# A change to a kernel

A Trainium2 kernel in raw Bass. Each change is traced through the code before it is run; then its result is given, and at the end why.

## The inputs

From the reference program:

~~~python
kernel_name = 'mk_gnn_ffn_d2_gnn_r16_70a71f'
~~~

The reference program's inputs, by name, type and shape:

~~~text
x: float32 [6250, 256]
src: int32 [100000]
dst: int32 [100000]
edge_attr_64: float32 [100000, 64]
L0_gnn_u: float32 [64, 128]
L0_gnn_W1: float32 [448, 512]
L0_gnn_b1: float32 [512]
L0_gnn_W2: float32 [512, 256]
L0_gnn_b2: float32 [256]
L0_ffn_Wr: float32 [256, 8]
L0_ffn_br: float32 [8]
L0_ffn_W1: float32 [8, 256, 512]
L0_ffn_b1: float32 [8, 512]
L0_ffn_W2: float32 [8, 512, 256]
L0_ffn_b2: float32 [8, 256]
L0_ffn_gamma: float32 [256]
L0_ffn_beta: float32 [256]
L1_gnn_W: float32 [256, 256]
L1_ffn_gate_w: float32 [256, 8]
L1_ffn_gate_b: float32 [8]
L1_ffn_w1: float32 [8, 256, 1024]
L1_ffn_b1: float32 [8, 1024]
L1_ffn_w2: float32 [8, 1024, 256]
L1_ffn_b2: float32 [8, 256]
~~~

## The kernel

This version passes the check below. Parts that the changes do not touch are left out, as marked.

~~~python
import concourse.bass as bass
from concourse import mybir
from contextlib import ExitStack
NODES, EDGES, D, DE, DG = 6250, 100000, 256, 64, 128
P = 125
T, ET = NODES // P, EDGES // P
GT = 2
G, N = T // GT, GT * P
EB = 10
B = ET // EB
K = 5
HID0, HID1, HID2 = 512, 512, 1024
E, CAP = 8, 977
SLOTS = 1000
# ... lines 15 to 20 stand in the diff
EPS = 1e-5
FMAX = 3.4028234663852886e38
class Steps:
    def __init__(self, sem=None):
        self.sem, self.base, self.k = sem, 0, 0
    def up(self):
        self.k += 1
# ... lines 28 to 47 stand in the diff
    ctx = ExitStack()
    with ctx:
        def sb(name, shape, dt=f32):
            return ctx.enter_context(nc.sbuf_tensor(name, shape, dt))
        def sem(name):
            return ctx.enter_context(nc.semaphore(name))
        def dram(name, rows, cols):
# ... lines 55 to 60 stand in the diff
        x = sb("x", [P, T, D])
# ... lines 62 to 68 stand in the diff
        yb = sb("yb", [P, 2, GT, D])
        wk = sb("wk", [P, 2, GT, D])
# ... lines 71 to 74 left out
        ident = sb("ident", [128, 128])
        before = sb("before", [P, P])
# ... lines 77 to 97 left out
        neg_half = sb("neg_half", [P, T])
        stat = sb("stat", [P, 2, GT, 6])
        mv = sb("mv", [P, 2, GT, 2])
        var = sb("var", [P, 2, GT])
        rstd = sb("rstd", [P, 2, GT])
        stat2 = sb("stat2", [P, 2, GT, 6])
# ... lines 104 to 109 stand in the diff
        deg = sb("deg", [P, T])
        has = sb("has", [P, T])
        dis = sb("dis", [P, T])
        biasA = sb("biasA", [128, 4])
# ... lines 114 to 131 left out
        ps = ctx.enter_context(nc.psum_tensor("ps", [128, 8, 512], f32))
# ... lines 133 to 153 left out
        w_at = mid[0:P, 1600:1600 + MB * EB]
        t_at = mid[0:P, 2450:2450 + MB * EB]
        step_i = mid[0:P, 3300:3300 + MB * EB]
        step_ii = hits_i = mid[0:P, 8400:8400 + MB * EB].bitcast(i32)
# ... lines 158 to 175 stand in the diff
        onto = mid[0:P, 5120:5120 + 2 * EB * P].rearrange("p (s t q) -> p s t q", s=2, t=EB)
        off = mid[0:P, 7620:7620 + EB * P].rearrange("p (t q) -> p t q", t=EB)
        tab = mid[0:P, 0:2 * K * GT * D].rearrange("p (s k t d) -> p s k t d", s=2, k=K, t=GT)
        xn3 = big[0:P, 0:T * XW].rearrange("p (t d) -> p t d", t=T)
# ... lines 180 to 189 left out
        x_in = a["x"].rearrange("(t p) d -> p t d", p=P)
# ... lines 191 to 194 left out
        es_v = [t[0:NODES, :].rearrange("(t p) d -> p t d", p=P) for t in edge_sum]
        sx_v = slot_x[0:E * SLOTS, :].rearrange("(e p t) d -> e p t d", e=E, t=ST)
        sy_v = slot_y[0:E * SLOTS, :].rearrange("(e p t) d -> e p t d", e=E, t=ST)
        s_dve, s_pool, s_act = sem("dve_steps"), sem("pool_steps"), sem("act_steps")
        s_raw, s_x, s_wA, s_cst, s_wB, s_b2r = sem("raw_ends_in"), sem("x_in"), sem("wA_in"), sem("small_in"), sem("wB_in"), sem("b2rows_in")
        s_zero, s_zeroed, s_ztab = sem("zeros_set"), sem("scratch_zeroed"), sem("tables_zeroed")
        s_iota, s_const = sem("iotas_set"), sem("constants_set")
        s_rawf, s_rawT, s_ends = sem("ends_as_float"), sem("ends_transposed"), sem("ends_in_columns")
        s_row, s_va = [sem(f"edge_rows_in{i}") for i in range(2)], [sem(f"edge_attr_in{i}") for i in range(2)]
# ... lines 204 to 213 stand in the diff
        s_wb, s_wbc, s_wBs = sem("router_w_in_psum"), sem("router_w_set"), sem("wB2_scaled")
# ... lines 215 to 224 left out
        s_mt = [sem(f"msg_scattered{k}") for k in range(K)]
# ... lines 226 to 239 left out
        def _(sp):
# ... lines 241 to 243 left out
            def load_block(b, s=None):
                s = b % 2 if s is None else s
                if not (isinstance(b, int) and b < 2):
                    sp.wait_ge(s_emm, b - 1)
# ... lines 248 to 267 stand in the diff
                sp.dma_start(wB1[:, :, k * HID1:(k + 1) * HID1],
# ... lines 269 to 275 left out
            def store_h(g, s=None):
                s = g % 2 if s is None else s
                sp.wait_ge(s_hrow, g + 1)
                sp.dma_start(h_v[:, bass.ds(g * GT, GT), :], hb[:, s]).then_inc(s_hw[s], 16)
            in_turns(sp, steps, store_h, G, 2, 3, 2)
            def load_dst(b, s=None):
                s = b % 2 if s is None else s
                if isinstance(b, int) and b < 2:
                    sp.wait_ge(s_t2, G)
# ... lines 285 to 316 left out
            def expert_io(e, s=None):
# ... lines 318 to 322 left out
                if not (isinstance(e, int) and e >= E - 2):
                    load_expert(e + 2, s0)
            in_turns(sp, steps, expert_io, E, 2, 2, 2)
            for c in range(T // EB):
                sp.wait_ge(s_fin, c + 1)
                sp.dma_start(out_v[:, c * EB:(c + 1) * EB, :], x[:, c * EB:(c + 1) * EB, :]).then_inc(s_out, 16)
            sp.wait_ge(s_out, 16 * (T // EB))
            sp.wait_ge(s_zeroed, 16 * 17)
        @block.scalar
        def _(act):
            steps = Steps()
            act.wait_ge(s_zero, 1)
            z = hT[0:P, 0, :, :].rearrange("p m n -> p (m n)")
# ... lines 336 to 342 stand in the diff
                act.dma_start(b1A[:, :], a["L0_gnn_b1"].rearrange("(c p) -> p c", p=128)).then_inc(s_cst, 16)
# ... lines 344 to 348 left out
            act.dma_start(beta[:, :], row("L0_ffn_beta")).then_inc(s_cst, 16)
# ... lines 350 to 360 stand in the diff
                    for k in range(K):
                        act.wait_ge(s_tab[k], 16 * EB // K * (b - 1))
# ... lines 363 to 369 stand in the diff
                i_ = act.activation(biasA[:, m:m + 1], ps[:, 7, m:m + 1], ACT.Identity, bias=b1A[:, m:m + 1])
            i_.then_inc(s_bAset, 1)
            act.wait_ge(s_bAset, 1)
# ... lines 373 to 380 stand in the diff
                    i_ = act.activation(xnT[:, c, bass.ds(g * N, N)], ps[:, 7, c * N:(c + 1) * N], ACT.Copy,
                                        accum_out=msum[:, c, bass.ds(g, 1)])
                i_.then_inc(s_t1e, 1)
            def mlp(g, s=None):
# ... lines 385 to 399 stand in the diff
            act.activation(rt[:, 2, :], rt[:, 1, :], ACT.Exp, accum_out=rt[:, 9, 0:1]).then_inc(s_e1x, 1)
# ... lines 401 to 409 left out
            def h_copy(g, s, turns):
                act.wait_ge(s_t2, g + 1)
                act.activation(xTg[:, s], ps[:, s, 0:2 * N].rearrange("p (c n) -> p c n", c=2), ACT.Copy).then_inc(s_t2e, 1)
                act.wait_ge(s_hm, g + 1)
                if not (isinstance(turns, int) and turns == 0):
                    act.wait_ge(s_hw[s], turns * 16)
# ... lines 416 to 418 left out
            def ffn0(g, s, turns):
                fixed = isinstance(g, int)
# ... lines 421 to 476 left out
            def expert(e, es=None):
                fixed = isinstance(e, int)
# ... lines 479 to 500 left out
        def _(pool):
# ... lines 502 to 523 left out
            pool.wait_ge(s_pool, steps.value())
            nc.gpsimd.iota(step_ii, [[1, MB * EB]], base=0, channel_multiplier=0).then_inc(s_pool, steps.up())
            nc.gpsimd.iota(iota_i[:, 0:8], [[100, 8]], base=0, channel_multiplier=1).then_inc(s_pool, steps.up())
            for k in range(EB - 1):
                nc.gpsimd.memset(pow2[:, k:k + 1], float(1 << k)).then_inc(s_pool, steps.up())
            for k in range(2):
                nc.gpsimd.memset(va[:, k, :, DE:DC], 1.0).then_inc(s_pool, steps.up())
            pool.wait_ge(s_pool, steps.value())
            nc.gpsimd.tensor_copy(tile_no[:, :], iota_i[:, 0:8]).then_inc(s_pool, steps.up())
            pool.wait_ge(s_pool, steps.value())
            nc.gpsimd.memset(iota_i[:, :], 0).then_inc(s_const, 1)
            pool.wait_ge(s_ztab, 16 * 3 * K)
            def edge_scatter(b, s=None):
                s = b % 2 if s is None else s
                pool.wait_ge(s_ecp, b + 1)
                for i in range(EB):
                    k = i % K
                    if not (isinstance(b, int) and b == 0 and i < K):
                        pool.wait_ge(s_tab[k], b * (16 * EB // K) + 16 * (i // K))
# ... lines 543 to 564 stand in the diff
                root(s_v2, s_r2, g + 1, rstd2[:, s, :], var2[:, s, :])
            in_turns(pool, steps, ffn0_roots, G, 2, 3, 2)
            pool.wait_ge(s_hw[0], 16 * ((G + 1) // 2))
            pool.wait_ge(s_hw[1], 16 * (G // 2))
# ... lines 569 to 616 left out
        def _(dve):
# ... lines 618 to 620 left out
            def settle(c=st):
                dve.wait_ge(c.sem, c.value())
            def settle_fixed():
                settle()
                dve.nop(nofuse=True)
# ... lines 626 to 639 left out
            for sign, op, bound in ((-1.0, ALU.is_lt, 0.0), (1.0, ALU.is_ge, float(P))):
# ... lines 641 to 643 left out
                v.scalar_tensor_tensor(lo, hl_w, -float(P), lo, ALU.mult, ALU.add).then_inc(s_dve, st.up())
                settle()
            def rows_to_add(s, col, rows, done, c=st):
                v.tensor_tensor(SL, S[:, s], not_first[:, :].unsqueeze(1).to_broadcast([P, EB, P]), ALU.mult).then_inc(c.sem, c.up())
                v.tensor_scalar(away[:, s], col, -1.0, spare[:, 0:1], ALU.mult, ALU.add).then_inc(c.sem, c.up())
# ... lines 649 to 651 left out
                v.tensor_tensor(dup[:, s], dup[:, s], away[:, s], ALU.mult).then_inc(c.sem, c.up())
                settle(c)
                v.tensor_tensor(rows, dup[:, s], col, ALU.add).then_inc(done, 1)
            def by_turns(body, total, c, first_turn=0):
                body(total[0], 0, total[0] // 2 + 1)
                had = c.value()
                body(total[0] + 1, 1, total[0] // 2 + 1)
                per, start = c.value() - had, c.value()
                with dve.Fori(total[0] // 2 + 1, total[1] // 2) as i:
                    for s in range(2):
                        c.base, c.k = start + (i * 2 + s - 2 - total[0]) * per, 0
# ... lines 663 to 670 stand in the diff
                col = src_f[:, bass.ds(b * EB, EB)]
                v.tensor_tensor(S[:, s], rowb[:, s], col.unsqueeze(2).to_broadcast([P, EB, P]), ALU.is_equal).then_inc(s_dve, st.up())
                if counts:
                    two = bass.ds(b * (2 * EB), 2 * EB)
                    v.tensor_tensor(ohh[:, s], hi_iota[:, :].unsqueeze(1).to_broadcast([P, 2 * EB, T]),
                                    hi[:, two].unsqueeze(2).to_broadcast([P, 2 * EB, T]), ALU.is_equal).then_inc(s_dve, st.up())
                    v.tensor_tensor(ohl[:, s], lo_iota[:, :].unsqueeze(1).to_broadcast([P, 2 * EB, P]),
# ... lines 678 to 684 stand in the diff
            v.tensor_scalar(has[:, :], cnt[:, :], 0.0, None, ALU.is_gt).then_inc(s_dve, st.up())
            v.tensor_scalar(deg[:, :], cnt[:, :], 1.0, None, ALU.max).then_inc(s_deg, 1)
# ... lines 687 to 691 left out
            v.tensor_scalar(walk_i[:, :], walk[:, 1:2], 1.0 / P, None, ALU.mult).then_inc(s_dve, st.up())
# ... lines 693 to 695 left out
            v.scalar_tensor_tensor(walk[:, 3:4], walk[:, 2:3], -float(P), walk[:, 1:2], ALU.mult, ALU.add).then_inc(s_dve, st.up())
            settle()
            for sign, op, bound in ((-1.0, ALU.is_lt, 0.0), (1.0, ALU.is_ge, float(P))):
                v.tensor_scalar(walk[:, 4:5], walk[:, 3:4], bound, sign, op, ALU.mult).then_inc(s_dve, st.up())
# ... lines 700 to 704 left out
            v.tensor_tensor(walk[:, 5:6], walk[:, 2:3], n_iota[0:T, 0:1], ALU.add).then_inc(s_dve, st.up())
# ... lines 706 to 717 stand in the diff
            at = w_at[0:1, :].rearrange("a (b k) -> a b k", k=EB)
            ws = hits[1][0:1, 0:MB * (EB - 1)].rearrange("a (b k) -> a b k", k=EB - 1)
            v.tensor_tensor(ws, at[:, :, 1:EB], at[:, :, 0:EB - 1], ALU.subtract).then_inc(s_dve, st.up())
            settle()
            v.tensor_tensor(ws, ws, pow2[:, :].unsqueeze(1).to_broadcast([1, MB, EB - 1]), ALU.mult).then_inc(s_dve, st.up())
            settle()
# ... lines 724 to 729 stand in the diff
                                   ps[0:P, 6:8, 0:MB * EB // 2], ALU.mult, ALU.subtract).then_inc(s_dve, st.up())
# ... lines 731 to 733 left out
            v.scalar_tensor_tensor(hits[1], not_dst[:, :], -float(P), hits[0], ALU.is_gt, ALU.mult).then_inc(s_dve, st.up())
            settle()
# ... lines 736 to 750 stand in the diff
                    v.bn_stats(stat_[:, s, t, :], rows(t)).then_inc(s_dve, st.up())
                settle_fixed()
                for t in range(GT):
                    v.bn_aggr(mv_of(t), stat_[:, s, t, :]).then_inc(s_dve, st.up())
                settle()
# ... lines 756 to 778 stand in the diff
                                b2A[:, :].unsqueeze(1).to_broadcast([P, GT, D]), ALU.add).then_inc(s_o0e, 1)
# ... lines 780 to 784 left out
                v.tensor_copy(mv1[:, bass.ds(g * GT, GT), :], mv2[:, s]).then_inc(s_dve, st.up())
                dve.wait_ge(s_r1, g + 1)
                if not (fixed and g < 2):
                    dve.wait_ge(s_t1, g - 1)
                for t in range(GT):
# ... lines 790 to 800 stand in the diff
            v.tensor_scalar(mean[:, :], mean[:, :], 1.0 / NODES, None, ALU.mult).then_inc(s_mean, 1)
# ... lines 802 to 804 left out
            def less_max(dst, src_, n):
                v.tensor_reduce(rt[:, 9, 6:7], src_, AX, ALU.max).then_inc(s_dve, st.up())
                settle()
                v.tensor_scalar(dst, src_, rt[:, 9, 6:7], None, ALU.subtract).then_inc(s_e1, 1)
                dve.wait_ge(s_e1x, n)
            def over_sum(dst, src_, at):
                v.reciprocal(rt[:, 9, at + 1:at + 2], rt[:, 9, at:at + 1]).then_inc(s_dve, st.up())
                settle()
                v.tensor_scalar(dst, src_, rt[:, 9, at + 1:at + 2], None, ALU.mult).then_inc(s_dve, st.up())
# ... lines 814 to 816 left out
            v.tensor_scalar(rt[:, 6, :], rt[:, 3, :], float(NODES), None, ALU.mult).then_inc(s_dve, st.up())
            settle()
            v.reciprocal(rt[:, 7, :], rt[:, 6, :]).then_inc(s_dve, st.up())
            settle()
            v.tensor_scalar(rt[:, 8, :], rt[:, 7, :], float(CAP), 1.0, ALU.mult, ALU.min).then_inc(s_dve, st.up())
# ... lines 822 to 839 left out
            def ffn0(g, s=None):
                fixed = isinstance(g, int)
# ... lines 842 to 924 left out
            def gate_rows(g, s):
                fixed = isinstance(g, int)
# ... lines 927 to 1003 left out
            def expert_out(e, es, turns):
                fixed = isinstance(e, int)
                for j in range(QE):
# ... lines 1007 to 1021 left out
                    v.tensor_scalar(r[:, 2], r[:, 1], FMAX, 1e4, ALU.is_gt, ALU.mult).then_inc(s_dve, st.up())
                    v.tensor_scalar(r[:, 0], r[:, 1], -FMAX, -1e4, ALU.is_lt, ALU.mult).then_inc(s_dve, st.up())
# ... lines 1024 to 1026 left out
                    v.scalar_tensor_tensor(r[:, 3], r[:, 1], -FMAX, r[:, 3], ALU.is_ge, ALU.mult).then_inc(s_dve, st.up())
# ... lines 1028 to 1036 left out
        def _(pe):
            steps = Steps()
            mm, tr = nc.tensor.matmul, nc.tensor.transpose
            pe.wait_ge(s_const, 1)
            pe.wait_ge(s_rawf, 1)
            for k in range(2):
# ... lines 1043 to 1051 stand in the diff
                    mm(ps[0:P, 7, 0:T], ohl[:, s, i, :], ohh[:, s, i, :], start=(first and s == 0 and i == 0), stop=(last and s == 1 and i == 2 * EB - 1))
# ... lines 1053 to 1065 stand in the diff
            mm(ps[0:T, 6, 1:2], before[0:T, 0:T], walk[:, 0:1], start=True, stop=False)
            mm(ps[0:T, 6, 1:2], ident[0:T, 0:T], walk[:, 0:1], start=False, stop=True).then_inc(s_schp, 1)
            pe.wait_ge(s_sch, 3)
            for h in range(2):
# ... lines 1070 to 1087 stand in the diff
            for m in range(4):
                i_ = mm(ps[:, 7, m:m + 1], wU[:, m * 128:(m + 1) * 128], u0[:, :], start=True, stop=True)
# ... lines 1090 to 1107 stand in the diff
                        i_ = tr(ps[:, 7, c * N + t * P:c * N + (t + 1) * P], xh[:, s, t, c * 128:(c + 1) * 128], ident[0:P, 0:P])
                i_.then_inc(s_t1, 1)
            def mlp(g, s=None):
# ... lines 1111 to 1136 stand in the diff
            for c in range(2):
                i_ = mm(ps[0:1, 6, 0:E], mean[:, c:c + 1], wr[:, c, :], start=(c == 0), stop=(c == 1))
            i_.then_inc(s_lg, 1)
            pe.wait_ge(s_o0e, G)
# ... lines 1141 to 1162 left out
            def ffn0(g, s=None):
                fixed = isinstance(g, int)
# ... lines 1165 to 1249 left out
            def expert(e, es, turns, last=False):
                fixed = isinstance(e, int)
# ... lines 1252 to 1300 left out
~~~

## The check

Each version is built for the chip and then run in the instruction-level simulator with its race detector on. The run must end, and the outputs must be finite and agree with the reference within bounds. A version can fail by a data race, a semaphore race, a deadlock, NaN or inf, wrong values, a read of memory that it has not written, or a refusal by the build. The simulator fills memory that was never written with NaN and refuses most reads of bytes that still belong to an earlier tile.

## Change 1, to the kernel above

~~~diff
--- before.py
+++ after.py
@@ -15,6 +15,10 @@
 ST = SLOTS // P
 DC = DE + 1
 HB = B // 2
+PLAN = 4
+STAT = T // 5
+AHEAD = HB + PLAN + STAT
+CT = 10
 TURNS = ET + T - 1
 MB = -(-TURNS // EB)
 XW = D + 1
@@ -28,20 +32,24 @@
         return 1
     def value(self):
         return self.base + self.k
-def in_turns(eng, steps, body, total, head, tail, unit):
-    for g in range(head):
-        before = steps.value()
+def in_turns(eng, steps, body, total, head, tail, unit, first=0):
+    per = 0
+    for g in range(first, first + head):
+        had = steps.value()
         body(g)
-    per, start = steps.value() - before, steps.value()
-    with eng.Fori(head // unit, (total - tail) // unit) as i:
+        per = steps.value() - had
+    start = steps.value()
+    with eng.Fori((first + head) // unit, (total - tail) // unit) as i:
         for s in range(unit):
             g = i * unit + s
-            steps.base, steps.k = start + (g - head) * per, 0
+            steps.base, steps.k = start + (g - first - head) * per, 0
             body(g, s)
             assert steps.k == per
-    steps.base, steps.k = start + (total - tail - head) * per, 0
+    steps.base, steps.k = start + (total - tail - first - head) * per, 0
     for g in range(total - tail, total):
         body(g)
+def uses(g, s, each):
+    return g * (each // 2) + (each - s * (each // 2))
 def build(nc, a, out):
     f32, bf16, i32, u32 = mybir.dt.float32, mybir.dt.bfloat16, mybir.dt.int32, mybir.dt.uint32
     ALU, ACT, AX = mybir.AluOpType, mybir.ActivationFunctionType, mybir.AxisListType.X
@@ -55,6 +63,7 @@
             return nc.dram_tensor(name, (rows, cols), f32, kind="Internal").ap()
         edge_sum = [dram(f"edge_sum{k}", NODES + P, DC) for k in range(K)]
         node_sum = [dram(f"node_sum{k}", NODES + P, D) for k in range(K)]
+        hid_x = nc.dram_tensor("hid_x", (G, 128, 4 * N), f32, kind="Internal").ap()
         h_rows = dram("h_rows", NODES, D)
         slot_x = dram("slot_x", E * SLOTS + NODES, XW)
         slot_y = dram("slot_y", E * SLOTS + P, D)
@@ -62,7 +71,9 @@
         big = sb("big", [128, T * XW])
         mid = sb("mid", [128, 10240])
         hT = sb("hT", [128, 2, 8, N])
-        xg = sb("xg", [P, 2, GT, D + DE])
+        xg = sb("xg", [P, 2, GT, D])
+        ag = sb("ag", [P, 2, GT, DE])
+        inv = sb("inv", [P, 2, GT])
         xh = sb("xh", [P, 2, GT, D])
         xTg = sb("xTg", [128, 2, 2, N])
         aT = sb("aT", [DE, 2, N])
@@ -104,6 +115,8 @@
         mv2 = sb("mv2", [P, 2, GT, 2])
         var2 = sb("var2", [P, 2, GT])
         rstd2 = sb("rstd2", [P, 2, GT])
+        stat5 = sb("stat5", [P, 5, 6])
+        mv5 = sb("mv5", [P, 5, 2])
         mv1 = sb("mv1", [P, T, 2])
         rstd1 = sb("rstd1", [P, T])
         cnt = sb("cnt", [P, T])
@@ -158,18 +171,19 @@
         sel = mid[0:100, 4150:4150 + 4 * MB * EB].rearrange("t (k q) -> t k q", k=4)
         past = mid[0:T - 1, 7550:7550 + MB * EB]
         hits = [mid[0:P, 8400 + k * MB * EB:8400 + (k + 1) * MB * EB] for k in range(2)]
-        agg = mid[0:P, 0:T * DC]
-        agg3 = agg.rearrange("p (t d) -> p t d", t=T)
-        part = mid[0:P, T * DC:2 * T * DC]
-        wA1 = mid[:, 6500:6500 + 3 * HID0].rearrange("p (c f) -> p c f", c=3)
-        wA2 = mid[:, 8036:8036 + 4 * D].rearrange("p (c d) -> p c d", c=4)
-        wU = mid[:, 9060:9060 + HID0]
+        agg = mid[0:P, 0:T * DC].rearrange("p (t d) -> p t d", t=T)
+        part = mid[0:P, 3250:3250 + (K - 1) * CT * DC].rearrange("p (k t d) -> p k t d", k=K - 1, t=CT)
+        wA1e = mid[0:DE, 5850:5850 + HID0]
+        wA2 = mid[:, 6362:6362 + 4 * D].rearrange("p (c d) -> p c d", c=4)
+        hx = mid[:, 7386:7386 + 2 * 4 * N].rearrange("p (s m n) -> p s m n", s=2, m=4)
+        wA1x = mid[:, 7386:7386 + 2 * HID0].rearrange("p (c f) -> p c f", c=2)
+        wU = mid[:, 8410:8410 + HID0]
         xnT = big[:, 0:2 * NODES].rearrange("p (c n) -> p c n", c=2)
         wB1 = mid[:, 0:2 * 2 * HID1].rearrange("p (c f) -> p c f", c=2)
         wB2 = mid[:, 2048:2048 + 8 * D].rearrange("p (c d) -> p c d", c=8)
         wrow = wk[0:1, 0].rearrange("a t d -> a (t d)")[:, 0:2 * P].rearrange("a (k p) -> a k p", k=2)
         b2rows = wk[0:1, 1]
-        hb = xg[:, :, :, 0:D]
+        hb = xg
         mg = mid[0:P, 0:2 * EB * D].rearrange("p (s t d) -> p s t d", s=2, t=EB)
         ms = mid[0:P, 2 * EB * D:4 * EB * D].rearrange("p (s t d) -> p s t d", s=2, t=EB)
         acc = big[0:P, T:T + T * D].rearrange("p (t d) -> p t d", t=T)
@@ -204,10 +218,13 @@
         s_esel, s_emm, s_ecp = sem("edge_select_set"), sem("edge_sums_in_psum"), sem("edge_sums_in_sbuf")
         s_tab = [sem(f"edge_scattered{k}") for k in range(K)]
         s_deg, s_dis = sem("degrees_set"), sem("dis_set")
-        s_part, s_added, s_agg = sem("edge_table_in"), sem("edge_table_added"), sem("edge_means_set")
+        s_part, s_added = sem("edge_tables_in"), sem("edge_tables_added")
+        s_hx, s_hxw, s_hxin = sem("x_hidden_in_sbuf"), sem("x_hidden_written"), [sem(f"x_hidden_back{i}") for i in range(2)]
+        s_a0, s_aT, s_aTe = sem("edge_means_set"), sem("edge_means_T_in_psum"), sem("edge_means_T_in_sbuf")
+        s_h1, s_hadd, s_h1e = sem("edge_hidden_in_psum"), sem("hidden_added"), sem("hidden_in_sbuf")
         s_bA, s_bAset = sem("u_term_in_psum"), sem("biasA_set")
         s_v0, s_r0, s_x0 = sem("ln0_var"), sem("ln0_rstd"), sem("ln0_rows")
-        s_t0, s_t0e, s_h0, s_h0e = sem("ln0_T_in_psum"), sem("ln0_T_in_sbuf"), sem("mlp_hidden_in_psum"), sem("mlp_hidden_in_sbuf")
+        s_t0, s_t0e, s_h0 = sem("ln0_T_in_psum"), sem("ln0_T_in_sbuf"), sem("x_hidden_in_psum")
         s_o0, s_o0e = sem("mlp_out_in_psum"), sem("mlp_out_read")
         s_v1, s_r1, s_x1, s_t1, s_t1e = sem("ln1_var"), sem("ln1_rstd"), sem("ln1_rows"), sem("ln1_T_in_psum"), sem("ln1_T_in_sbuf")
         s_mean, s_lg, s_e1, s_e1x, s_e2x, s_rid = sem("mean_set"), sem("logits_in_psum"), sem("router_args"), sem("router_exp"), sem("router_rows"), sem("router_ids")
@@ -248,20 +265,37 @@
                 sp.dma_start(rowb[:, s], a["src"][bass.ds(b * (EB * P), EB * P)].partition_broadcast(P)
                              .rearrange("p (t q) -> p t q", t=EB)).then_inc(s_row[s], 16)
                 sp.dma_start(va[:, s, :, 0:DE], attr[:, bass.ds(b * EB, EB), :]).then_inc(s_va[s], 16)
-            in_turns(sp, steps, load_block, B, 2, 2, 2)
+            in_turns(sp, steps, load_block, AHEAD - 4, 2, 0, 2)
             sp.wait_ge(s_sched, 1)
             w1 = a["L0_gnn_W1"]
-            sp.dma_start(wA1[:, 0:2, :], w1[0:D, :].rearrange("(c p) f -> p c f", p=128)).then_inc(s_wA, 16)
-            sp.dma_start(wA1[0:DE, 2, :], w1[D:D + DE, :]).then_inc(s_wA, 16)
+            sp.dma_start(wA1x, w1[0:D, :].rearrange("(c p) f -> p c f", p=128)).then_inc(s_wA, 16)
             sp.dma_start(wU, w1[D + DE:D + DE + DG, :]).then_inc(s_wA, 16)
+            sp.dma_start(wA1e, w1[D:D + DE, :]).then_inc(s_wA, 16)
             sp.dma_start(wA2, a["L0_gnn_W2"].rearrange("(c p) d -> p c d", p=128)).then_inc(s_wA, 16)
+            in_turns(sp, steps, load_block, B, 0, 0, 2, first=AHEAD - 4)
+            def load_chunk(c):
+                if c:
+                    sp.wait_ge(s_added, c * (K - 1))
+                for k in range(K):
+                    sp.dma_start(part[:, k - 1] if k else agg[:, c * CT:(c + 1) * CT, :],
+                                 es_v[k][:, c * CT:(c + 1) * CT, :]).then_inc(s_part, 16)
+            def load_hidden(g, s=None):
+                s = g % 2 if s is None else s
+                if not (isinstance(g, int) and g < 2):
+                    sp.wait_ge(s_h1e, g * 2 - 2)
+                sp.dma_start(hx[:, s], hid_x[bass.ds(g, 1)].rearrange("a p (m n) -> p (a m) n", m=4)).then_inc(s_hxin[s], 16)
             for k in range(K):
                 sp.wait_ge(s_tab[k], 16 * EB // K * B)
-                if k >= 2:
-                    sp.wait_ge(s_added, k - 1)
-                sp.dma_start((part if k else agg).rearrange("p (t d) -> p t d", t=T), es_v[k]).then_inc(s_part, 16)
-                if k:
-                    sp.wait_ge(s_added, k)
+            load_chunk(0)
+            sp.wait_ge(s_hxw, 16 * G)
+            load_hidden(0)
+            load_hidden(1)
+            load_chunk(1)
+            for c in range(2, T // CT):
+                load_chunk(c)
+                load_hidden(c)
+            load_hidden(T // CT)
+            in_turns(sp, steps, load_hidden, G, 0, 3, 2, first=T // CT + 1)
             sp.wait_ge(s_rid, 1)
             for k in range(2):
                 e = sp.value_load(rt_id[0:1, k:k + 1], min_val=0, max_val=E - 1)
@@ -336,7 +370,6 @@
             for k in range(K):
                 for c in range(3):
                     act.dma_start(edge_sum[k].rearrange("(p t) d -> p (t d)", p=P)[:, c * 1105:(c + 1) * 1105], z[:, 0:1105]).then_inc(s_ztab, 16)
-            act.dma_start(x[:, :, :], x_in).then_inc(s_x, 16)
             def row(name):
                 return a[name].partition_broadcast(P)
             with nc.allow_non_contiguous_dma(reason="biases and u[0] as columns"):
@@ -350,11 +383,9 @@
             act.dma_start(wG[:, :, :], a["L1_gnn_W"].rearrange("(c p) e -> p c e", p=128)).then_inc(s_cst, 16)
             act.dma_start(gw[:, :, :], a["L1_ffn_gate_w"].rearrange("(c p) e -> p c e", p=128)).then_inc(s_cst, 16)
             act.dma_start(gb[:, :], row("L1_ffn_gate_b")).then_inc(s_cst, 16)
+            act.dma_start(slot_y[E * SLOTS:E * SLOTS + P, :], z[:, 0:D]).then_inc(s_zeroed, 16)
             sx_z = slot_x[0:E * SLOTS, :].rearrange("(p c r) d -> p c (r d)", p=P, c=16)
-            for c in range(16):
-                act.dma_start(sx_z[:, c, :], z[:, 0:4 * XW]).then_inc(s_zeroed, 16)
-            act.dma_start(slot_y[E * SLOTS:E * SLOTS + P, :], z[:, 0:D]).then_inc(s_zeroed, 16)
-            def edge_copy(b, s=None):
+            def edge_copy(b, s=None, tile=False, slots=False):
                 s = b % 2 if s is None else s
                 act.wait_ge(s_emm, b + 1)
                 if not (isinstance(b, int) and b < 2):
@@ -363,7 +394,14 @@
                 act.activation(ma[:, s].rearrange("p (h t) d -> p h (t d)", h=2),
                                ps[0:P, 2 + 2 * s:4 + 2 * s, 0:EB // 2 * DC], ACT.Copy)
                 act.activation(idx_a[:, s, :], firsts[:, s], ACT.Copy).then_inc(s_ecp, 1)
-            in_turns(act, steps, edge_copy, B, 2, 2, 2)
+                if tile:
+                    act.dma_start(x[:, bass.ds(b, 1), :], x_in[:, bass.ds(b, 1), :]).then_inc(s_x, 16)
+                if slots:
+                    act.dma_start(sx_z[:, bass.ds(b, 1), :], z[:, 0:4 * XW].unsqueeze(1)).then_inc(s_zeroed, 16)
+            in_turns(act, steps, lambda b, s=None: edge_copy(b, s, tile=True, slots=True), 16, 2, 0, 2)
+            in_turns(act, steps, lambda b, s=None: edge_copy(b, s, tile=True), T, 0, 0, 2, first=16)
+            for b in range(T, AHEAD):
+                edge_copy(b)
             act.wait_ge(s_bA, 1)
             act.wait_ge(s_cst, 160)
             for m in range(4):
@@ -373,8 +411,34 @@
             act.wait_ge(s_zeroed, 16 * 17)
             def T0_copy(g, s):
                 act.wait_ge(s_t0, g + 1)
-                act.activation(xTg[:, s], ps[:, s, 0:2 * N].rearrange("p (c n) -> p c n", c=2), ACT.Copy)
-                act.activation(aT[:, s], ps[0:DE, 6, s * N:(s + 1) * N], ACT.Copy).then_inc(s_t0e, 1)
+                act.activation(xTg[:, s], ps[:, s, 0:2 * N].rearrange("p (c n) -> p c n", c=2), ACT.Copy).then_inc(s_t0e, 1)
+            def hidden_x(g, s):
+                if not (isinstance(g, int) and g == 0):
+                    act.wait_ge(s_hxw, g * 16)
+                for m in range(4):
+                    act.wait_ge(s_h0, g * 4 + (m + 1))
+                    act.activation(hT[:, s, m, :], ps[:, 6 + m % 2, 0:N], ACT.Identity, bias=biasA[:, m:m + 1]).then_inc(s_hx, 1)
+                act.wait_ge(s_hx, g * 4 + 4)
+                act.dma_start(hid_x[bass.ds(g, 1)].rearrange("a p (m n) -> p (a m) n", m=4), hT[:, s, 0:4, :]).then_inc(s_hxw, 16)
+            def ahead(g, s=None):
+                s = g % 2 if s is None else s
+                edge_copy(g + AHEAD, s)
+                T0_copy(g, s)
+                if not (isinstance(g, int) and g == 0):
+                    hidden_x(g - 1, 1 - s)
+            in_turns(act, steps, ahead, G, 2, 1, 2)
+            edge_copy(B - 1)
+            hidden_x(G - 1, (G - 1) % 2)
+            act.wait_ge(s_hxw, 16 * G)
+            def aT_copy(g, s):
+                act.wait_ge(s_aT, g + 1)
+                act.activation(aT[:, s], ps[0:DE, 6, s * N:(s + 1) * N], ACT.Copy).then_inc(s_aTe, 1)
+            def hidden(g, s):
+                if not (isinstance(g, int) and g < 2):
+                    act.wait_ge(s_o0, g - 1)
+                for j in range(2):
+                    act.wait_ge(s_hadd, g * 2 + (j + 1))
+                    act.activation(hT[:, s, 2 * j:2 * j + 2, :], hx[:, s, 2 * j:2 * j + 2, :], ACT.Relu).then_inc(s_h1e, 1)
             def T1_copy(g, s):
                 act.wait_ge(s_t1, g + 1)
                 for c in range(2):
@@ -385,15 +449,14 @@
                 fixed = isinstance(g, int)
                 s = g % 2 if s is None else s
                 if not (fixed and g == G - 1):
-                    T0_copy(g + 1, 1 - s)
-                if not (fixed and g < 2):
-                    act.wait_ge(s_o0, g - 1)
-                for m in range(4):
-                    act.wait_ge(s_h0, g * 4 + (m + 1))
-                    act.activation(hT[:, s, m, :], ps[:, 2 + m % 2, 0:N], ACT.Relu, bias=biasA[:, m:m + 1]).then_inc(s_h0e, 1)
+                    hidden(g + 1, 1 - s)
+                if not (fixed and g >= G - 2):
+                    aT_copy(g + 2, s)
                 if not (fixed and g == 0):
                     T1_copy(g - 1, 1 - s)
-            T0_copy(0, 0)
+            aT_copy(0, 0)
+            aT_copy(1, 1)
+            hidden(0, 0)
             in_turns(act, steps, mlp, G, 2, 3, 2)
             T1_copy(G - 1, (G - 1) % 2)
             act.wait_ge(s_e1, 1)
@@ -543,22 +606,30 @@
                     pool.nop(nofuse=True)
                     nc.gpsimd.indirect_dma_start(edge_sum[k], bass.IndirectOffsetOnAxis(idx_a[:, s, i:i + 1], 0),
                                                  ma[:, s, i, :], None, compute_op=ALU.add).then_inc(s_tab[k], 16)
-            in_turns(pool, steps, edge_scatter, B, 2, 2, 2)
+            def root(ready, done, n, out_, in_):
+                pool.wait_ge(ready, n)
+                nc.gpsimd.tensor_tensor(out_, in_, neg_half[:, 0:in_.shape[1]], ALU.pow).then_inc(done, 1)
+            in_turns(pool, steps, edge_scatter, AHEAD, 2, 0, 2)
+            root(s_v0, s_r0, 1, rstd1[:, :], rstd1[:, :])
             pool.wait_ge(s_deg, 1)
             nc.gpsimd.tensor_tensor(dis[:, :], deg[:, :], neg_half[:, :], ALU.pow).then_inc(s_pool, steps.up())
             pool.wait_ge(s_pool, steps.value())
             nc.gpsimd.tensor_tensor(dis[:, :], dis[:, :], has[:, :], ALU.mult).then_inc(s_dis, 1)
-            def root(ready, done, n, out_, in_):
-                pool.wait_ge(ready, n)
-                nc.gpsimd.tensor_tensor(out_, in_, neg_half[:, 0:GT], ALU.pow).then_inc(done, 1)
+            in_turns(pool, steps, edge_scatter, B, 0, 0, 2, first=AHEAD)
+            def sum_chunk(c):
+                rows = agg[:, c * CT:(c + 1) * CT, :]
+                pool.wait_ge(s_part, 16 * K * (c + 1))
+                for k in range(K - 1):
+                    nc.gpsimd.tensor_tensor(rows, rows, part[:, k], ALU.add).then_inc(s_added, 1)
+                    pool.wait_ge(s_added, c * (K - 1) + k + 1)
             def mlp_roots(g, s=None):
                 s = g % 2 if s is None else s
-                if not (isinstance(g, int) and g >= G - 2):
-                    root(s_v0, s_r0, g + 3, rstd[:, s, :], var[:, s, :])
                 root(s_v1, s_r1, g + 1, rstd1[:, bass.ds(g * GT, GT)], var2[:, s, :])
-            root(s_v0, s_r0, 1, rstd[:, 0, :], var[:, 0, :])
-            root(s_v0, s_r0, 2, rstd[:, 1, :], var[:, 1, :])
-            in_turns(pool, steps, mlp_roots, G, 2, 3, 2)
+            sum_chunk(0)
+            for c in range(1, T // CT):
+                sum_chunk(c)
+                mlp_roots(c - 1)
+            in_turns(pool, steps, mlp_roots, G, 0, 3, 2, first=T // CT - 1)
             def ffn0_roots(g, s=None):
                 s = g % 2 if s is None else s
                 root(s_vB, s_rB, g + 1, rstd[:, s, :], var[:, s, :])
@@ -663,8 +734,9 @@
                         body(i * 2 + s, s, i + 1)
                         assert c.k == per
                 c.base, c.k = start + (total[1] - total[0] - 2) * per, 0
-            def edge_select(b, s, turn, counts):
-                dve.wait_ge(s_row[s], turn * 16)
+            def edge_select(b, s=None, counts=False):
+                s = b % 2 if s is None else s
+                dve.wait_ge(s_row[s], uses(b, s, 16))
                 if not (isinstance(b, int) and b < 2):
                     dve.wait_ge(s_emm, b - 1)
                     dve.wait_ge(s_ecp, b - 1)
@@ -678,7 +750,8 @@
                                     lo[:, two].unsqueeze(2).to_broadcast([P, 2 * EB, P]), ALU.is_equal).then_inc(s_dve, st.up())
                 settle()
                 rows_to_add(s, col, firsts[:, s], s_esel)
-            by_turns(lambda b, s, turn: edge_select(b, s, turn, True), (0, HB), st)
+            in_turns(dve, st, lambda b, s=None: edge_select(b, s, counts=True), HB, 2, 0, 2)
+            edge_select(HB)
             dve.wait_ge(s_emm, HB)
             v.tensor_copy(cnt[:, :], ps[0:P, 7, 0:T]).then_inc(s_sch, 1)
             dve.wait_ge(s_sch, 1)
@@ -706,12 +779,15 @@
             v.tensor_copy(step_i, step_ii).then_inc(s_dve, st.up())
             settle()
             v.tensor_scalar(past, step_i[0:T - 1, :], walk[0:T - 1, 5:6], None, ALU.is_gt).then_inc(s_sch, 1)
+            edge_select(HB + 1)
             dve.wait_ge(s_schp, 3)
             v.tensor_copy(w_at.rearrange("p (h q) -> p h q", h=2), ps[0:P, 0:2, 0:MB * EB // 2]).then_inc(s_dve, st.up())
             settle()
             v.tensor_tensor(t_at, step_i, w_at, ALU.subtract).then_inc(s_dve, st.up())
             settle()
             for c in range(8):
+                if c == 4:
+                    edge_select(HB + 2)
                 if c >= 4:
                     dve.wait_ge(s_schp, c)
                 v.tensor_scalar(sel[:, c % 4, :], t_at[0:100, :], tile_no[0:100, c:c + 1], None, ALU.is_equal).then_inc(s_sch, 1)
@@ -724,6 +800,7 @@
             v.tensor_reduce(wsum[:, :], ws, AX, ALU.add).then_inc(s_dve, st.up())
             settle()
             v.scalar_tensor_tensor(words[:, :], wsum[:, :], 64.0, at[:, :, 0:1].rearrange("a b k -> a (b k)"), ALU.mult, ALU.add).then_inc(s_dve, st.up())
+            edge_select(HB + 3)
             dve.wait_ge(s_schp, 11)
             v.tensor_copy(src_at[:, :].rearrange("p (h q) -> p h q", h=2), ps[0:P, 2 * 0:2, 0:MB * EB // 2]).then_inc(s_dve, st.up())
             v.scalar_tensor_tensor(not_dst[:, :].rearrange("p (h q) -> p h q", h=2), w_at.rearrange("p (h q) -> p h q", h=2), float(P),
@@ -736,15 +813,34 @@
             v.tensor_reduce(met[:, :], hits[1], AX, ALU.add).then_inc(s_sch, 1)
             dve.wait_ge(s_schp, 12)
             v.tensor_scalar(in_order[:, :], ps[0:1, 0, 0:1], float(EDGES), None, ALU.is_equal).then_inc(s_sched, 1)
-            by_turns(lambda b, s, turn: edge_select(b, s, turn, False), (HB, B), st)
-            for k in range(1, K):
-                dve.wait_ge(s_part, 16 * (k + 1))
-                v.tensor_tensor(agg, agg, part, ALU.add).then_inc(s_added, 1)
-                dve.wait_ge(s_added, k)
-            v.tensor_scalar(cnt[:, :], agg3[:, :, DE:DC].rearrange("p t a -> p (t a)"), 1.0, None, ALU.max).then_inc(s_dve, st.up())
-            settle()
-            v.reciprocal(cnt[:, :], cnt[:, :]).then_inc(s_dve, st.up())
-            settle()
+            def edges_and_stats(b, s=None):
+                edge_select(b, s)
+                tiles = (b - (HB + PLAN)) * 5
+                dve.nop(nofuse=True)
+                for t in range(5):
+                    v.bn_stats(stat5[:, t, :], x[:, bass.ds(tiles + t, 1), :].rearrange("p a d -> p (a d)")).then_inc(s_dve, st.up())
+                settle_fixed()
+                for t in range(5):
+                    v.bn_aggr(mv5[:, t, :], stat5[:, t, :]).then_inc(s_dve, st.up())
+                settle()
+                v.tensor_copy(mv1[:, bass.ds(tiles, 5), :], mv5[:, :, :]).then_inc(s_dve, st.up())
+                settle()
+            dve.wait_ge(s_x, 16 * T)
+            in_turns(dve, st, edges_and_stats, AHEAD, 2, 0, 2, first=HB + PLAN)
+            v.tensor_scalar(rstd1[:, :], mv1[:, :, 1:2].rearrange("p t a -> p (t a)"), EPS, None, ALU.add).then_inc(s_v0, 1)
+            def ahead(g, s=None):
+                s = g % 2 if s is None else s
+                edge_select(g + AHEAD, s)
+                if not (isinstance(g, int) and g < 2):
+                    dve.wait_ge(s_t0, g - 1)
+                for t in range(GT):
+                    n = bass.ds(g * GT + t, 1)
+                    i_ = v.tensor_scalar(xg[:, s, t, :], x[:, n, :].rearrange("p a d -> p (a d)"),
+                                         mv1[:, n, 0:1].rearrange("p a d -> p (a d)"), rstd1[:, n], ALU.subtract, ALU.mult)
+                i_.then_inc(s_x0, 1)
+            dve.wait_ge(s_r0, 1)
+            in_turns(dve, st, ahead, G, 2, 1, 2)
+            edge_select(B - 1)
             def ln_stats(rows, s, stat_, mv_of, var_, ready):
                 dve.nop(nofuse=True)
                 for t in range(GT):
@@ -756,23 +852,30 @@
                 for t in range(GT):
                     i_ = v.tensor_scalar(var_[:, s, t:t + 1], mv_of(t)[:, 1:2], EPS, None, ALU.add)
                 i_.then_inc(ready, 1)
-            def ln0(g, s):
-                ln_stats(lambda t: x[:, bass.ds(g * GT + t, 1), :].rearrange("p a d -> p (a d)"), s, stat,
-                         lambda t: mv[:, s, t, :], var, s_v0)
-                dve.wait_ge(s_r0, g + 1)
+            def edge_means(g, s):
+                chunk = g * GT // CT if isinstance(g, int) else T // CT - 1
+                dve.wait_ge(s_added, (K - 1) * (chunk + 1))
                 if not (isinstance(g, int) and g < 2):
-                    dve.wait_ge(s_t0, g - 1)
-                for t in range(GT):
-                    v.tensor_scalar(xg[:, s, t, 0:D], x[:, bass.ds(g * GT + t, 1), :].rearrange("p a d -> p (a d)"),
-                                    mv[:, s, t, 0:1], rstd[:, s, t:t + 1], ALU.subtract, ALU.mult)
-                    i_ = v.tensor_scalar(xg[:, s, t, D:D + DE], agg3[:, bass.ds(g * GT + t, 1), 0:DE].rearrange("p a d -> p (a d)"),
-                                         cnt[:, bass.ds(g * GT + t, 1)], None, ALU.mult)
-                i_.then_inc(s_x0, 1)
+                    dve.wait_ge(s_aT, g - 1)
+                rows = agg[:, bass.ds(g * GT, GT), :]
+                v.tensor_scalar(inv[:, s, :], rows[:, :, DE:DC].rearrange("p t a -> p (t a)"), 1.0, None, ALU.max).then_inc(s_dve, st.up())
+                settle()
+                v.reciprocal(inv[:, s, :], inv[:, s, :]).then_inc(s_dve, st.up())
+                settle()
+                v.tensor_tensor(ag[:, s], rows[:, :, 0:DE], inv[:, s, :].unsqueeze(2).to_broadcast([P, GT, DE]), ALU.mult).then_inc(s_a0, 1)
+            def add_hidden(g, s):
+                dve.wait_ge(s_hxin[s], uses(g, s, 16))
+                for j in range(2):
+                    half = hx[:, s, 2 * j:2 * j + 2, :]
+                    dve.wait_ge(s_h1, g * 2 + (j + 1))
+                    v.tensor_tensor(half, half, ps[:, 2 + j, 0:2 * N].rearrange("p (m n) -> p m n", m=2), ALU.add).then_inc(s_hadd, 1)
             def mlp(g, s=None):
                 fixed = isinstance(g, int)
                 s = g % 2 if s is None else s
+                if not (fixed and g == G - 1):
+                    add_hidden(g + 1, 1 - s)
                 if not (fixed and g >= G - 2):
-                    ln0(g + 2, s)
+                    edge_means(g + 2, s)
                 xs = x[:, bass.ds(g * GT, GT), :]
                 dve.wait_ge(s_o0, g + 1)
                 v.tensor_tensor(yb[:, s], ps[0:P, 4 + s, :].rearrange("p (t d) -> p t d", t=GT),
@@ -790,11 +893,11 @@
                     i_ = v.tensor_scalar(xh[:, s, t, :], x[:, bass.ds(g * GT + t, 1), :].rearrange("p a d -> p (a d)"),
                                          mv2[:, s, t, 0:1], rstd1[:, bass.ds(g * GT + t, 1)], ALU.subtract, ALU.mult)
                 i_.then_inc(s_x1, 1)
-            dve.wait_ge(s_x, 16)
             dve.wait_ge(s_cst, 160)
-            ln0(0, 0)
-            ln0(1, 1)
-            in_turns(dve, st, mlp, G, 2, 3, 2)
+            edge_means(0, 0)
+            edge_means(1, 1)
+            add_hidden(0, 0)
+            in_turns(dve, st, mlp, G, 4, 3, 2)
             dve.wait_ge(s_t1e, G)
             v.tensor_reduce(mean[:, :], msum[:, :, :], AX, ALU.add).then_inc(s_dve, st.up())
             settle()
@@ -1043,9 +1146,10 @@
                 for c in range(8):
                     i_ = tr(ps[0:P, 2 * k + c // 4, (c % 4) * 100:(c % 4 + 1) * 100], raw_f[:, k, c, :], ident[0:100, 0:100])
             i_.then_inc(s_rawT, 1)
-            def edge_sums(b, s, turns, first=False, counts=False, last=False):
+            def edge_sums(b, s=None, first=False, counts=False, last=False):
+                s = b % 2 if s is None else s
                 pe.wait_ge(s_esel, b + 1)
-                pe.wait_ge(s_va[s], turns * 16)
+                pe.wait_ge(s_va[s], uses(b, s, 16))
                 if not first:
                     pe.wait_ge(s_ecp, b - 1)
                 for i in range(2 * EB if counts else 0):
@@ -1053,13 +1157,12 @@
                 for i in range(EB):
                     i_ = mm(ps[0:P, 2 + 2 * s + i // 5, (i % 5) * DC:(i % 5 + 1) * DC], S[:, s, i, :], va[:, s, i, :], start=True, stop=True)
                 i_.then_inc(s_emm, 1)
-            edge_sums(0, 0, 1, first=True, counts=True)
-            edge_sums(1, 1, 1, first=True, counts=True)
-            with pe.Fori(1, HB // 2 - 1) as i:
-                edge_sums(i * 2, 0, i + 1, counts=True)
-                edge_sums(i * 2 + 1, 1, i + 1, counts=True)
-            edge_sums(HB - 2, 0, HB // 2, counts=True, last=True)
-            edge_sums(HB - 1, 1, HB // 2, counts=True, last=True)
+            edge_sums(0, first=True, counts=True)
+            edge_sums(1, first=True, counts=True)
+            in_turns(pe, steps, lambda b, s=None: edge_sums(b, s, counts=True), HB - 2, 0, 0, 2, first=2)
+            edge_sums(HB - 2, counts=True, last=True)
+            edge_sums(HB - 1, counts=True, last=True)
+            edge_sums(HB)
             pe.wait_ge(s_sch, 1)
             mm(ps[0:T, 6, 0:1], cnt[:, :], ones[:, 0:1], start=True, stop=True).then_inc(s_schp, 1)
             pe.wait_ge(s_sch, 2)
@@ -1070,18 +1173,20 @@
                 q = slice(h * MB * EB // 2, (h + 1) * MB * EB // 2)
                 i_ = mm(ps[0:P, h, 0:MB * EB // 2], ones[0:T - 1, :], past[:, q], start=True, stop=True)
             i_.then_inc(s_schp, 1)
+            edge_sums(HB + 1)
             for c in range(8):
+                if c == 4:
+                    edge_sums(HB + 2)
                 pe.wait_ge(s_sch, c + 4)
                 for k in range(2):
                     for h in range(2):
                         q = slice(h * MB * EB // 2, (h + 1) * MB * EB // 2)
                         i_ = mm(ps[0:P, 6 * k + h, 0:MB * EB // 2], raw_f[:, k, c, :], sel[:, c % 4, q], start=(c == 0), stop=(c == 7))
                 i_.then_inc(s_schp, 1)
+            edge_sums(HB + 3)
             pe.wait_ge(s_sch, 12)
             mm(ps[0:1, 0, 0:1], met[:, :], ones[:, 0:1], start=True, stop=True).then_inc(s_schp, 1)
-            with pe.Fori(HB // 2, B // 2) as i:
-                edge_sums(i * 2, 0, i + 1)
-                edge_sums(i * 2 + 1, 1, i + 1)
+            in_turns(pe, steps, edge_sums, AHEAD, 0, 0, 2, first=HB + PLAN)
             pe.wait_ge(s_wA, 64)
             pe.wait_ge(s_cst, 160)
             pe.wait_ge(s_sched, 1)
@@ -1090,18 +1195,51 @@
             i_.then_inc(s_bA, 1)
             def T0(g, s):
                 pe.wait_ge(s_x0, g + 1)
+                if not (isinstance(g, int) and g < 2):
+                    pe.wait_ge(s_t0e, g - 1)
+                for t in range(GT):
+                    for c in range(2):
+                        i_ = tr(ps[:, s, c * N + t * P:c * N + (t + 1) * P], xg[:, s, t, c * 128:(c + 1) * 128], ident[0:P, 0:P])
+                i_.then_inc(s_t0, 1)
+            def hidden_x(g, s):
+                pe.wait_ge(s_t0e, g + 1)
+                for m in range(4):
+                    if isinstance(g, int) and g == 0 and m < 2:
+                        pe.wait_ge(s_bAset, 1)
+                    else:
+                        pe.wait_ge(s_hx, g * 4 + (m - 1))
+                    for c in range(2):
+                        i_ = mm(ps[:, 6 + m % 2, 0:N], wA1x[:, c, m * 128:(m + 1) * 128], xTg[:, s, c, :], start=(c == 0), stop=(c == 1))
+                    i_.then_inc(s_h0, 1)
+            def ahead(g, s=None):
+                s = g % 2 if s is None else s
+                edge_sums(g + AHEAD, s)
+                T0(g, s)
                 if not (isinstance(g, int) and g == 0):
-                    pe.wait_ge(s_t0e, g)
-                for t in range(GT):
-                    for c in range(2):
-                        tr(ps[:, s, c * N + t * P:c * N + (t + 1) * P], xg[:, s, t, c * 128:(c + 1) * 128], ident[0:P, 0:P])
-                    i_ = tr(ps[0:DE, 6, s * N + t * P:s * N + (t + 1) * P], xg[:, s, t, D:D + DE], ident[0:P, 0:P])
-                i_.then_inc(s_t0, 1)
+                    hidden_x(g - 1, 1 - s)
+            in_turns(pe, steps, ahead, G, 2, 1, 2)
+            edge_sums(B - 1)
+            hidden_x(G - 1, (G - 1) % 2)
+            def means_T(g, s):
+                pe.wait_ge(s_a0, g + 1)
+                if isinstance(g, int) and g == 0:
+                    pe.wait_ge(s_hx, 4 * G)
+                else:
+                    pe.wait_ge(s_aTe, g)
+                for t in range(GT):
+                    i_ = tr(ps[0:DE, 6, s * N + t * P:s * N + (t + 1) * P], ag[:, s, t, :], ident[0:P, 0:P])
+                i_.then_inc(s_aT, 1)
+            def hidden(g, s):
+                pe.wait_ge(s_aTe, g + 1)
+                for j in range(2):
+                    if not (isinstance(g, int) and g == 0):
+                        pe.wait_ge(s_hadd, g * 2 + (j - 1))
+                    for m in (2 * j, 2 * j + 1):
+                        i_ = mm(ps[:, 2 + j, m % 2 * N:(m % 2 + 1) * N], wA1e[:, m * 128:(m + 1) * 128], aT[:, s, :], start=True, stop=True)
+                    i_.then_inc(s_h1, 1)
             def T1(g, s):
                 pe.wait_ge(s_x1, g + 1)
-                if isinstance(g, int) and g == 0:
-                    pe.wait_ge(s_bAset, 1)
-                else:
+                if not (isinstance(g, int) and g == 0):
                     pe.wait_ge(s_t1e, g)
                 for t in range(GT):
                     for c in range(2):
@@ -1111,26 +1249,22 @@
                 fixed = isinstance(g, int)
                 s = g % 2 if s is None else s
                 if not (fixed and g == G - 1):
-                    T0(g + 1, 1 - s)
-                pe.wait_ge(s_t0e, g + 1)
-                for m in range(4):
-                    if not (fixed and g == 0 and m < 2):
-                        pe.wait_ge(s_h0e, g * 4 + (m - 1))
-                    f = slice(m * 128, (m + 1) * 128)
-                    for c in range(2):
-                        mm(ps[:, 2 + m % 2, 0:N], wA1[:, c, f], xTg[:, s, c, :], start=(c == 0), stop=False)
-                    mm(ps[:, 2 + m % 2, 0:N], wA1[0:DE, 2, f], aT[:, s, :], start=False, stop=True).then_inc(s_h0, 1)
-                if not (fixed and g == 0):
-                    T1(g - 1, 1 - s)
-                pe.wait_ge(s_h0e, g * 4 + 4)
+                    hidden(g + 1, 1 - s)
+                if not (fixed and g >= G - 2):
+                    means_T(g + 2, s)
+                pe.wait_ge(s_h1e, g * 2 + 2)
                 if not (fixed and g < 2):
                     pe.wait_ge(s_o0e, g - 1)
                 for t in range(GT):
                     for m in range(4):
                         i_ = mm(ps[0:P, 4 + s, t * D:(t + 1) * D], hT[:, s, m, t * P:(t + 1) * P], wA2[:, m, :], start=(m == 0), stop=(m == 3))
                 i_.then_inc(s_o0, 1)
+                if not (fixed and g == 0):
+                    T1(g - 1, 1 - s)
             pe.wait_ge(s_ecp, B)
-            T0(0, 0)
+            means_T(0, 0)
+            means_T(1, 1)
+            hidden(0, 0)
             in_turns(pe, steps, mlp, G, 2, 3, 2)
             T1(G - 1, (G - 1) % 2)
             pe.wait_ge(s_mean, 1)
~~~

### Trace

1. Hunks in order.
- Constants: PLAN=4, STAT=10, AHEAD=40+4+10=54, CT=10. From the head: T=50, G=25, N=250, EB=10, B=80, HB=40, K=5, DC=65.
- `in_turns` gains `first`; `uses` is new.
- New DRAM `hid_x`. `xg` shrinks; `ag`, `inv`, `stat5`, `mv5` are new. `mid` is re-cut into `agg`, `part`, `wA1e`, `wA2`, `hx`, `wA1x`, `wU`; `hb = xg`.
- New semaphores `s_hx`, `s_hxw`, `s_hxin`, `s_a0`, `s_aT`, `s_aTe`, `s_h1`, `s_hadd`, `s_h1e`.
- SP: blocks 0 to 49 load, then weights, then blocks 50 to 79, then edge-table chunks and hidden reloads.
- ACT: the single `x` DMA goes; one tile of `x` per edge copy for b=0..49, one slot-zeroing DMA for b=0..15; `hidden_x`, `ahead`, `hidden`, `aT_copy`.
- Pool: scatter split at AHEAD, `rstd1` root, `sum_chunk`, `mlp_roots`.
- DVE: `edge_select(HB)` to `edge_select(HB + 3)` spread through the planning code, then `edges_and_stats` for 44..53, `ahead`, `edge_means`, `add_hidden`.
- PE: the matching `edge_sums`, `hidden_x`, `means_T`, `hidden`; PSUM banks 0 to 7.

2. Loop helper. With head=0, `per = 0`, and `assert steps.k == per` requires bodies that never call `steps.up()`. The printed ACT, PE, Pool and SP bodies used with head 0 call none. DVE uses head 2 or 4. Ranges: `edges_and_stats` runs 44, 45, then `Fori(23, 27)` = 46..53. DVE `ahead` runs 0, 1, `Fori(1, 12)` = 2..23, then 24. `load_hidden` runs `Fori(3, 11)` = 6..21, then 22, 23, 24. `mlp_roots` runs 4..21, then 22..24. Every range lands on even starts. No build fault appears here.

3. `uses(g, s, 16)` = 8g + 16 - 8s. g=0: 16; g=1, s=1: 16; g=2: 32; g=43, s=1: 344+8=352=22·16, which is the 22nd load on slot 1. The count is exact.

4. `mid` in columns: `agg` 0..3250, `part` 3250..5850, `wA1e` 5850..6362, `wA2` 6362..7386, `hx` 7386..9386, `wA1x` 7386..8410, `wU` 8410..8922. The overlap of `hx` with `wA1x`/`wU`: could a reload overwrite weights still being read? SP does `sp.wait_ge(s_hxw, 16 * G)` before `load_hidden(0)`. Every `s_hxw` DMA follows `act.wait_ge(s_hx, g*4+4)`, and hence the matmuls of that group; `wU` was read earlier on PE. Closed. SBUF growth is 1024+256+4+30+10-1280 = 44 floats per partition, which is small.

5. PSUM while planning is interleaved: edge sums write banks 2..5 (`2 + 2 * s + i // 5`). Planning writes `ps[0:P, h]` and `6 * k + h`, banks 0, 1, 6, 7. Counts use bank 7, read after `dve.wait_ge(s_emm, HB)`; `edge_sums(HB)` has no counts. The banks are disjoint, so this closes. Whether SBUF scratch such as `SL` shares `mid` with the planning arrays stands in left-out lines.

6. Slot zeroing: `z` is `hT[0:P, 0]`, and `hidden_x` writes `hT`. Totals: 1 for `slot_y` + 16 for `slot_x` = 17, and `act.wait_ge(s_zeroed, 16 * 17)` stands before `T0_copy`/`hidden_x`. Closed.

7. `x` loading. The removed line was `act.dma_start(x[:, :, :], x_in).then_inc(s_x, 16)`, with nothing in front of it on the edge path. The new line is inside `edge_copy`: `if tile: act.dma_start(x[:, bass.ds(b, 1), :], ...).then_inc(s_x, 16)`. It comes after `act.wait_ge(s_emm, b + 1)`. The calls: b=0, 1, then `Fori(1, 8)` = 2..15, then `Fori(8, 25)` = 16..49. That makes 50 DMAs, 800 in total, and tile 49 is issued only once `s_emm` ≥ 50.

8. The consumer: DVE runs `dve.wait_ge(s_x, 16 * T)`, 800, directly before `in_turns(dve, st, edges_and_stats, AHEAD, 2, 0, 2, first=HB + PLAN)`. Which edge blocks has DVE selected by then? `in_turns(... edge_select(... counts=True), HB, 2, 0, 2)` gives 0..39. Then follow `edge_select(HB)`, `HB + 1`, `HB + 2` (at c == 4) and `HB + 3`, i.e. 40, 41, 42, 43. So 44 blocks, and `s_esel` = 44.

9. Can `s_x` reach 800 with 44 selects? PE `edge_sums(b)` begins with `pe.wait_ge(s_esel, b + 1)`. Block 43 passes with 44. Block 44 needs 45, which only `edge_select(44)` gives, and that is called in `edges_and_stats(44)` behind the `s_x` wait. Thus `s_emm` stops at 44. ACT passes `edge_copy(43)` (wait 44), issues tile 43, and stops in `edge_copy(44)` on `s_emm` ≥ 45. DMAs issued: tiles 0..43, 44·16 = 704. DVE wants 800; the missing 96 are tiles 44..49.

10. Could another increment supply the 96? The old version waited `dve.wait_ge(s_x, 16)` for one DMA, and the diff removes that DMA. The only printed increment now is the one in `edge_copy`, which is per tile. Could ACT issue tile 44 earlier than its own wait? The wait stands before the DMA in the same ACT program, and per the Trainium skill's DMA page a semaphore wait happens on the issuing sequencer before dispatch, so no DMA leaves early. The cycle is DVE (`s_x`) → ACT (`s_emm` 45) → PE (`s_esel` 45) → DVE. It holds on every schedule.

11. The others at that point: Pool finishes `edge_scatter(43)` and waits `s_ecp` ≥ 45. SP has loaded blocks up to 45 (`s_emm` ≥ 44 holds) and waits at block 46 for 45. Nobody else frees the ring.

12. Does something fail sooner? Up to block 43 the engines follow the earlier edge pattern. PE and DVE interleave in the same order: `s_sch` 3, block 41, four `sel` steps, block 42, four more, block 43, then the final planning steps. DVE's `dve.wait_ge(s_schp, 11)` follows `edge_select(HB + 3)`, while PE's eight group increments precede `edge_sums(HB + 3)`, so planning ends. `s_x` and `s_zeroed` are awaited only at full totals, so shared increments raise no ambiguity. No earlier printed fault was found.

13. Later places, briefly: `means_T(0)` waits `s_hx` ≥ 100 before bank 6 is reused, and `add_hidden` follows both `s_hxin` and `s_h1`. These look ordered, but the run never gets there.

14. Weighing: the cycle of steps 8 to 10 is certain and arithmetic (704 against 800). The open point of step 5 about unseen scratch is only possible. The forecast is that the run stops with DVE on `s_x`, ACT and PE waiting on block 44.

Verdict before the run: it deadlocks (chance of passing: 3 in 100).

### Result

The version deadlocked.

~~~text
DeadlockException: Deadlock detected!
simulate(): machine quiescent with 5 timeline(s) still parked — deadlock:
  Core 0: PE waits for DVE, DVE waits for ACT, ACT waits for PE.
  The program has branches, so an instruction said to be still to come may never run.
  Core 0: PE is stuck at I-11401 (FusedRegOps, just before kernel.py:1158): edge_select_set (Sem121) is 44 and must be >= 45. DVE I-4379 (TensorTensor, kernel.py:725) would add 1, but comes 7 instructions after I-4368, where DVE is stuck; 9 more instructions would add to it.
  Core 0: DVE is stuck at I-4368 (EventSemaphore, just before kernel.py:744): x_in (Sem104) is 704 and must be >= 800. ACT I-763 (DMACopy, kernel.py:398) adds 16 on each pass of its loop, and ACT is stuck in that loop at I-11141; 1 more instruction would add to it.
  Core 0: ACT is stuck at I-11141 (FusedRegOps, just before kernel.py:394): edge_sums_in_psum (Sem122) is 44 and must be >= 45. PE I-8388 (Matmult, kernel.py:1158) would add 1, but comes 11 instructions after I-11401, where PE is stuck; 7 more instructions would add to it.
  Core 0: SP is stuck at I-11085 (FusedRegOps, just before kernel.py:265): edge_sums_in_psum (Sem122) is 44 and must be >= 45. PE I-8388 (Matmult, kernel.py:1158) would add 1, but comes 11 instructions after I-11401, where PE is stuck; 7 more instructions would add to it.
  ... the rest is left out
~~~

## Trying a fix

Step 9 found it: DVE's `x_in` is 704 against 800, while PE lacks `edge_select_set` 45 and ACT `edge_sums_in_psum` 45. All `x` DMAs must be issued by block 43; two tiles per copy finish at block 24, after 25 DMAs, so the wait becomes 400.

~~~diff
--- before.py
+++ after.py
@@ -396,11 +396,12 @@
                 act.activation(idx_a[:, s, :], firsts[:, s], ACT.Copy).then_inc(s_ecp, 1)
                 if tile:
-                    act.dma_start(x[:, bass.ds(b, 1), :], x_in[:, bass.ds(b, 1), :]).then_inc(s_x, 16)
+                    act.dma_start(x[:, bass.ds(b * 2, 2), :], x_in[:, bass.ds(b * 2, 2), :]).then_inc(s_x, 16)
                 if slots:
                     act.dma_start(sx_z[:, bass.ds(b, 1), :], z[:, 0:4 * XW].unsqueeze(1)).then_inc(s_zeroed, 16)
             in_turns(act, steps, lambda b, s=None: edge_copy(b, s, tile=True, slots=True), 16, 2, 0, 2)
-            in_turns(act, steps, lambda b, s=None: edge_copy(b, s, tile=True), T, 0, 0, 2, first=16)
-            for b in range(T, AHEAD):
-                edge_copy(b)
+            in_turns(act, steps, lambda b, s=None: edge_copy(b, s, tile=True), T // 2 - 1, 0, 0, 2, first=16)
+            edge_copy(T // 2 - 1, tile=True)
+            edge_copy(T // 2)
+            in_turns(act, steps, edge_copy, AHEAD, 0, 0, 2, first=T // 2 + 1)
             act.wait_ge(s_bA, 1)
             act.wait_ge(s_cst, 160)
@@ -826,5 +827,5 @@
                 v.tensor_copy(mv1[:, bass.ds(tiles, 5), :], mv5[:, :, :]).then_inc(s_dve, st.up())
                 settle()
-            dve.wait_ge(s_x, 16 * T)
+            dve.wait_ge(s_x, 16 * (T // 2))
             in_turns(dve, st, edges_and_stats, AHEAD, 2, 0, 2, first=HB + PLAN)
             v.tensor_scalar(rstd1[:, :], mv1[:, :, 1:2].rearrange("p t a -> p (t a)"), EPS, None, ALU.add).then_inc(s_v0, 1)
~~~

Copies 0 to 24 issue tiles 0 to 49 in pairs, and 25 times 16 is 400. Copy 24 needs `s_emm` at 25, below the 44 reached before the wait. The loops cover 16 to 23 and 26 to 53, with 24 and 25 written out, so parity holds. The wait still takes the whole total. The remaining risk is a fault in the newly reached hidden-term or edge-mean phases, whose printed waits pair up; left-out aliases stay open. Chance of passing: 77 in 100.

The patched version passed the check.

The run confirms that the ring is gone and that the phases behind it, which the first run never reached, pass too; the patched version was not run on a chip. The patch cures the fault. It gives up the pace of one tile per copy up to block 49, and keeps the full-total wait. Another place to mend is in front of ACT's edge loops: one DMA for tiles 44 to 49 there, with per-tile loads up to block 43. That makes 45 DMAs, so DVE's wait would have to become 720; this variant was not run.

## Why change 1 failed

The deciding rule comes from the code: each engine meets its waits in program order, so a wait for a full total needs every piece to be issued without help from behind that wait. In the first kernel a single DMA of all of `x`, issued ahead of the edge loop, protected the statistics. A chip would hang too: the debugging page of the Trainium skill lists unsatisfiable semaphore waits as a cause of hangs, and its DMA page puts the wait on the issuing sequencer before dispatch.

The trace in hindsight. The forecast of a deadlock was right, and steps 8 and 9 decided it. Step 11 is confirmed for SP, which the message shows waiting for block 44's sums. Step 2's finding of no build fault and step 12's finding of no earlier stop are borne out by the run reaching this point. Step 5 left a doubt about scratch in left-out lines; the patched version passed the check with those lines unchanged. Step 13 concerns code that the failing run did not reach; the patched version ran through it and passed.

To carry over. When one bulk load is split into pieces issued inside another engine's paced loop, count how many turns of that loop can finish while the consumer stands at its full-total wait, and check that the last piece is issued within that count.
